# Loop semaphores that guard reuse across trips given a starting count of one, with their waits and precomputed wait values shifted to match

A Trainium2 kernel in raw Bass, reviewed for correctness before it was run.

## The reference

~~~python
import numpy as np
import jax
import jax.numpy as jnp
def _softmax(x, axis=-1):
    return jax.nn.softmax(x, axis=axis)
def _gelu(x):
    return jax.nn.gelu(x, approximate=True)
def _silu(x):
    return jax.nn.silu(x)
def _sigmoid(x):
    return jax.nn.sigmoid(x)
def _layernorm(x, axis=-1, eps=1e-05):
    m = jnp.mean(x, axis=axis, keepdims=True)
    v = jnp.var(x, axis=axis, keepdims=True)
    return (x - m) / jnp.sqrt(v + eps)
def _scatter_add(tgt, idx, src, axis=0):
    return tgt.at[idx].add(src)
def _segment_sum(src, seg, n):
    return jax.ops.segment_sum(src, seg, n)
kernel_name = 'mk_prb_d1_jaxref_r4_dbcecd'
def setup_inputs(seed: int=0):
    np.random.seed(seed)
    _w = jnp.asarray
    def _L0_attn_setup():
        import jax, jax.numpy as jnp
        import numpy as np
        B, L, D_IN, D_OUT, H, WIN = (1, 512, 256, 256, 16, 64)
        D_H = D_OUT // H
        key = jax.random.key(seed)
        ks = jax.random.split(key, 5)
        s = 0.02
        return {'x': jax.random.normal(ks[0], (B, L, D_IN), dtype=jnp.float32), 'Wq': jax.random.normal(ks[1], (D_IN, D_OUT), dtype=jnp.float32) * s, 'Wk': jax.random.normal(ks[2], (D_IN, D_OUT), dtype=jnp.float32) * s, 'Wv': jax.random.normal(ks[3], (D_IN, D_OUT), dtype=jnp.float32) * s, 'Wo': jax.random.normal(ks[4], (D_OUT, D_IN), dtype=jnp.float32) * s}
    _L0_attn_in = _L0_attn_setup()
    def _L0_ffn_setup():
        import jax, jax.numpy as jnp
        import numpy as np
        EPS = 1e-06
        LN_EPS = 1e-05
        def _absmean_core(W):
            gamma = jnp.mean(jnp.abs(W)) + EPS
            Ws = W / gamma
            Wq = jnp.sign(Ws) * jnp.minimum(jnp.round(jnp.abs(Ws)), 1.0)
            return (Wq, gamma)
        @jax.custom_vjp
        def absmean(W):
            return _absmean_core(W)[0]
        def _absmean_fwd(W):
            Wq, gamma = _absmean_core(W)
            return (Wq, gamma)
        def _absmean_bwd(gamma, g):
            return (g / gamma,)
        absmean.defvjp(_absmean_fwd, _absmean_bwd)
        def layernorm(x, w, b, eps=LN_EPS):
            mu = jnp.mean(x, axis=-1, keepdims=True)
            var = jnp.mean((x - mu) ** 2, axis=-1, keepdims=True)
            return (x - mu) * jax.lax.rsqrt(var + eps) * w + b
        key = jax.random.key(seed)
        k1, k2, k3 = jax.random.split(key, 3)
        d, h = (256, 1024)
        B, T = (8, 512)
        return {'x': jax.random.normal(k1, (B, T, d), jnp.float32), 'W_fc': jax.random.normal(k2, (h, d), jnp.float32), 'ln_w': jnp.ones((h,), jnp.float32), 'ln_b': jnp.zeros((h,), jnp.float32), 'W_proj': jax.random.normal(k3, (d, h), jnp.float32)}
    _L0_ffn_in = _L0_ffn_setup()
    _d = {'L0_attn_x': _L0_attn_in['x'], 'L0_attn_Wq': _L0_attn_in['Wq'], 'L0_attn_Wk': _L0_attn_in['Wk'], 'L0_attn_Wv': _L0_attn_in['Wv'], 'L0_attn_Wo': _L0_attn_in['Wo'], 'L0_ffn_W_fc': _L0_ffn_in['W_fc'], 'L0_ffn_ln_w': _L0_ffn_in['ln_w'], 'L0_ffn_ln_b': _L0_ffn_in['ln_b'], 'L0_ffn_W_proj': _L0_ffn_in['W_proj']}
    _x0 = _d['L0_attn_x']
    _d['L0_attn_x'] = jax.random.normal(jax.random.fold_in(jax.random.key(seed), 1), (8, 512, 256), dtype=_x0.dtype)
    del _x0
    return _d
def reference(L0_attn_x, L0_attn_Wq, L0_attn_Wk, L0_attn_Wv, L0_attn_Wo, L0_ffn_W_fc, L0_ffn_ln_w, L0_ffn_ln_b, L0_ffn_W_proj):
    def _L0_attn_ref(x, Wq, Wk, Wv, Wo):
        import jax, jax.numpy as jnp
        import numpy as np
        B, L, D_IN, D_OUT, H, WIN = (1, 512, 256, 256, 16, 64)
        D_H = D_OUT // H
        Bx, Lx, _ = x.shape
        W = min(WIN, Lx)
        scale = D_H ** (-0.5)
        def split_heads(t):
            return t.reshape(Bx, Lx, H, D_H).transpose(0, 2, 1, 3)
        q = split_heads(x @ Wq)
        k = split_heads(x @ Wk)
        v = split_heads(x @ Wv)
        offsets = jnp.arange(W) - (W - 1)
        idx = jnp.arange(Lx)[:, None] + offsets[None, :]
        invalid = idx < 0
        idx = jnp.clip(idx, 0, Lx - 1)
        k_win = jnp.take(k, idx, axis=2)
        v_win = jnp.take(v, idx, axis=2)
        scores = jnp.einsum('bhld,bhlwd->bhlw', q, k_win) * scale
        scores = jnp.where(invalid[None, None, :, :], -jnp.inf, scores)
        attn = jax.nn.softmax(scores, axis=-1)
        ctx = jnp.einsum('bhlw,bhlwd->bhld', attn, v_win)
        ctx = ctx.transpose(0, 2, 1, 3).reshape(Bx, Lx, D_OUT)
        return ctx @ Wo
    def _L0_ffn_ref(x, W_fc, ln_w, ln_b, W_proj):
        import jax, jax.numpy as jnp
        import numpy as np
        EPS = 1e-06
        LN_EPS = 1e-05
        def _absmean_core(W):
            gamma = jnp.mean(jnp.abs(W)) + EPS
            Ws = W / gamma
            Wq = jnp.sign(Ws) * jnp.minimum(jnp.round(jnp.abs(Ws)), 1.0)
            return (Wq, gamma)
        @jax.custom_vjp
        def absmean(W):
            return _absmean_core(W)[0]
        def _absmean_fwd(W):
            Wq, gamma = _absmean_core(W)
            return (Wq, gamma)
        def _absmean_bwd(gamma, g):
            return (g / gamma,)
        absmean.defvjp(_absmean_fwd, _absmean_bwd)
        def layernorm(x, w, b, eps=LN_EPS):
            mu = jnp.mean(x, axis=-1, keepdims=True)
            var = jnp.mean((x - mu) ** 2, axis=-1, keepdims=True)
            return (x - mu) * jax.lax.rsqrt(var + eps) * w + b
        h = jnp.einsum('btd,hd->bth', x, absmean(W_fc))
        h = jax.nn.gelu(h, approximate=False)
        h = layernorm(h, ln_w, ln_b)
        return jnp.einsum('bth,dh->btd', h, absmean(W_proj))
    x = L0_attn_x
    xn = _layernorm(x, axis=-1)
    x = x + _L0_attn_ref(xn, L0_attn_Wq, L0_attn_Wk, L0_attn_Wv, L0_attn_Wo) + _L0_ffn_ref(xn, L0_ffn_W_fc, L0_ffn_ln_w, L0_ffn_ln_b, L0_ffn_W_proj)
    return x
_drawn_inputs = setup_inputs
def setup_inputs(seed=0):
    import zlib
    import numpy as np
    out = dict(_drawn_inputs(seed))
    spreads = {'L0_ffn_ln_w': (1.0, 0.2), 'L0_ffn_ln_b': (0.0, 0.1)}
    factors = {'L0_attn_Wq': 8.0, 'L0_attn_Wk': 8.0, 'L0_attn_Wv': 8.0, 'L0_attn_Wo': 8.0}
    for name, (base, spread) in spreads.items():
        noise = np.random.default_rng([zlib.crc32(name.encode()), seed]).standard_normal(out[name].shape)
        drawn = base * np.exp(spread * noise) if base else spread * noise
        out[name] = jnp.asarray(drawn.astype(out[name].dtype))
    for name, factor in factors.items():
        out[name] = (out[name] * factor).astype(out[name].dtype)
    return out
~~~

## The kernel before

This version passed the check below.

~~~python
import concourse.bass as bass
from concourse import mybir
from contextlib import ExitStack
def attention_and_ternary_ffn(
    nc: bass.Bass,
    x: bass.AP,
    w_q: bass.AP,
    w_k: bass.AP,
    w_v: bass.AP,
    w_o: bass.AP,
    w_fc: bass.AP,
    ln_w: bass.AP,
    ln_b: bass.AP,
    w_proj: bass.AP,
    out: bass.AP,
):
    fp32 = mybir.dt.float32
    fp16 = mybir.dt.float16
    bf16 = mybir.dt.bfloat16
    u32 = mybir.dt.uint32
    ALU = mybir.AluOpType
    ACT = mybir.ActivationFunctionType
    AX = mybir.AxisListType
    P = 128
    NB, L, D = x.shape
    HID = w_fc.shape[1]
    H = 16
    DH = D // H
    W = 64
    NT = L // P
    KD = D // P
    NH = HID // P
    NF = NH // 2
    NJ = L // W
    NP = H // 2
    HALF = NJ // 2
    VC = 2 * DH + 1
    LN_EPS = 1e-5
    EPS = 1e-6
    NEG = -1e38
    SMALLEST = 2.0 ** -100
    ctx = ExitStack()
    with ctx:
        def sb(name, shape, dt):
            return ctx.enter_context(nc.sbuf_tensor(name, shape, dt))
        def sem(name):
            return ctx.enter_context(nc.semaphore(name))
        x_in = sb("x_in", [P, NT, D], fp32)
        w_raw = sb("w_raw", [P, 4, KD, D], fp32)
        w_hi = sb("w_hi", [P, 4, KD, D], fp16)
        w_lo = sb("w_lo", [P, 4, KD, D], fp16)
        fc_t = sb("fc_t", [P, KD, HID], fp16)
        proj_t = sb("proj_t", [P, NH, D], fp16)
        lnw = sb("lnw", [P, NH], fp32)
        lnb = sb("lnb", [P, NH], fp32)
        lnw_s = sb("lnw_s", [P, NH], fp32)
        red = sb("red", [P, 8], fp32)
        redall = sb("redall", [P, 8], fp32)
        pow2 = sb("pow2", [P, 5], fp32)
        inv2 = sb("inv2", [P, 5], fp32)
        theta = sb("theta", [P, 2], fp32)
        ntheta = sb("ntheta", [P, 2], fp32)
        exp_scale = sb("exp_scale", [P, 1], fp32)
        attn_scale = sb("attn_scale", [P, 1], fp32)
        crow = sb("crow", [1, 2 * D], fp32)
        csum = sb("csum", [P, 2, D], fp32)
        ident = sb("ident", [P, P], fp32)
        ones = sb("ones", [P, P], fp32)
        expo = sb("expo", [P, NT], fp32)
        onehot = sb("onehot", [P, P], bf16)
        mask_q = sb("mask_q", [P, 2, 4, P], bf16)
        mask_k = sb("mask_k", [P, 2, P], bf16)
        bn6 = sb("bn6", [P, NT, 6], fp32)
        mv = sb("mv", [P, NT, 2], fp32)
        veps = sb("veps", [P, NT], fp32)
        rstd = sb("rstd", [P, NT], fp32)
        xn = sb("xn", [P, NT, D], fp32)
        res = sb("res", [P, NT, D], fp32)
        xt_hi = sb("xt_hi", [P, KD, L], fp16)
        xt_lo = sb("xt_lo", [P, KD, L], fp16)
        qk_split = sb("qk_split", [P, 2, KD, 2, L], fp16)
        q_stack = sb("q_stack", [P, NP, NJ, P], fp16)
        k_stack = sb("k_stack", [P, NP, W + L], fp16)
        v_even = sb("v_even", [P, NT, NP, VC], fp32)
        v_odd = sb("v_odd", [P, NT, NP, VC], fp32)
        gel = sb("gel", [P, NF, 2, L], fp32)
        gsq = sb("gsq", [P, NF, 2, L], fp32)
        fc_raw = gel[:, 0:NF // 2].rearrange("p i a n -> p (i a n)").rearrange("p (k n) -> p k n", k=KD)
        proj_raw = gel[:, NF // 2:NF].rearrange("p i a n -> p (i a n)").rearrange("p (k n) -> p k n", k=NH)
        proj_t32 = gsq[:, 0:NF // 2].rearrange("p i a n -> p (i a n)").rearrange("p (k n) -> p k n", k=NH)
        below = gsq[:, NF // 2:NF].rearrange("p i a n -> p (i a n)").bitcast(fp16)[:, 0:NH * D]
        gsum = sb("gsum", [P, 2, 2, L], fp32)
        g_hi = sb("g_hi", [P, NH, L], fp16)
        g_lo = sb("g_lo", [P, NH, L], fp16)
        negmax = sb("negmax", [P, NJ, NP], fp32)
        mt = sb("mt", [4 * NP, 2, 3, P], bf16)
        mt_left = sb("mt_left", [4 * NP, 2, 2, P], fp32)
        shift = sb("shift", [P, NJ, NP * P], bf16)
        probs = sb("probs", [P, 3, NP, P], fp32)
        rden = sb("rden", [P, NJ, NP], fp32)
        ctxn = sb("ctxn", [P, NJ, NP, DH], fp32)
        ct_hi = sb("ct_hi", [P, 2, L], fp16)
        ct_lo = sb("ct_lo", [P, 2, L], fp16)
        moments = sb("moments", [P, NT, 2], fp32)
        msq = sb("msq", [P, NT], fp32)
        var2 = sb("var2", [P, NT], fp32)
        rstd2 = sb("rstd2", [P, NT], fp32)
        rs2 = sb("rs2", [P, NT], fp32)
        nrm2 = sb("nrm2", [P, NT], fp32)
        y_ffn = sb("y_ffn", [P, NT, D], fp32)
        y_out = sb("y_out", [P, NT, D], fp32)
        y_tmp = sb("y_tmp", [P, NT, D], fp32)
        scratch = nc.dram_tensor("qk_scratch", [2, 2, D, L], fp16, kind="Internal").ap()
        big = [ctx.enter_context(nc.psum_tensor(f"big{i}", [P, 2, 512], fp32)) for i in range(3)]
        small = [ctx.enter_context(nc.psum_tensor(f"small{i}", [P, 512], fp32)) for i in range(2)]
        PER = {}
        def event(name, per, unit=1):
            s = sem(name)
            PER[name] = (s, per * unit, unit)
            return name
        x_loaded = event("x_loaded", 1, 16)
        scratch_written = [event(f"scratch_written{s}", 2, 16) for s in range(2)]
        stacks_loaded = event("stacks_loaded", 16, 16)
        v_shifted = event("v_shifted", 2, 16)
        shift_loaded = [event(f"shift_loaded{h}", 3, 16) for h in range(2)]
        stored = event("stored", NT, 16)
        xt_done = event("xt_done", 1)
        qk_done = event("qk_done", 2)
        v_done = event("v_done", 1)
        fc_done = event("fc_done", NF)
        sa_done = event("sa_done", NJ)
        mt_done = event("mt_done", 2)
        mom_done = event("mom_done", 1)
        proj_done = event("proj_done", NT)
        st_done = event("st_done", NJ)
        pv_done = event("pv_done", NJ)
        ct_done = event("ct_done", 2)
        wo_done = event("wo_done", NT)
        xt_hi_ready = event("xt_hi_ready", 1)
        qk_hi_ready = event("qk_hi_ready", 2)
        v_ready = event("v_ready", 1)
        gelu_ready = event("gelu_ready", NF)
        square_ready = event("square_ready", NF)
        exp_ready = event("exp_ready", NJ)
        ct_hi_ready = event("ct_hi_ready", 2)
        xn_ready = event("xn_ready", 1)
        veps_ready = event("veps_ready", 1)
        xt_ready = event("xt_ready", 1)
        qk_ready = event("qk_ready", 2)
        g_hi_ready = event("g_hi_ready", NH)
        g_ready = event("g_ready", NH)
        max_ready = event("max_ready", NJ)
        mt_ready = event("mt_ready", 2)
        moments_ready = event("moments_ready", 1)
        var_ready = event("var_ready", 1)
        proj_added = event("proj_added", NT)
        ffn_ready = event("ffn_ready", NT)
        rden_ready = event("rden_ready", NJ)
        ctx_ready = event("ctx_ready", NJ)
        ct_ready = event("ct_ready", 2)
        y_ready = event("y_ready", NT)
        STEPS = 25
        dve_step = event("dve_step", STEPS)
        res_ready = event("res_ready", 1)
        rstd_ready = event("rstd_ready", 1)
        rstd2_ready = event("rstd2_ready", 1)
        SUMS = 2 * (NF - 1)
        sum_ready = event("sum_ready", SUMS)
        w_loaded = sem("w_loaded")
        fc_loaded = sem("fc_loaded")
        ln_loaded = sem("ln_loaded")
        pool_const = sem("pool_const")
        consts_ready = sem("consts_ready")
        dve_pre = sem("dve_pre")
        red_ready = sem("red_ready")
        red_done = sem("red_done")
        crow_done = sem("crow_done")
        crow_ready = sem("crow_ready")
        csum_done = sem("csum_done")
        weights_ready = sem("weights_ready")
        proj_t_ready = sem("proj_t_ready")
        csum_ready = sem("csum_ready")
        def wait(eng, b, name, n):
            s, per, unit = PER[name]
            eng.wait_ge(s, b * per + n * unit)
        def sig(name):
            return PER[name][0], PER[name][2]
        READ_OUT = {"xt": xt_ready, "qk": qk_ready, "v": v_ready, "fc": gelu_ready, "sa": max_ready,
                    "mt": mt_ready, "mom": moments_ready, "proj": proj_added, "st": exp_ready,
                    "pv": ctx_ready, "ct": ct_ready, "wo": y_ready}
        ORDER = [("xt", 0), ("qk", 0), ("qk", 1), ("v", 0), ("fc", 0), ("fc", 1), ("fc", 2), ("fc", 3),
                 ("sa", 0), ("sa", 1), ("sa", 2), ("sa", 3), ("mom", 0), ("proj", 0), ("mt", 0),
                 ("sa", 4), ("sa", 5), ("proj", 1), ("sa", 6), ("sa", 7), ("proj", 2), ("mt", 1),
                 ("st", 0), ("st", 1), ("proj", 3), ("st", 2), ("pv", 0), ("st", 3), ("pv", 1), ("st", 4), ("pv", 2),
                 ("st", 5), ("pv", 3), ("st", 6), ("pv", 4), ("ct", 0), ("st", 7), ("pv", 5), ("pv", 6),
                 ("pv", 7), ("ct", 1), ("wo", 0), ("wo", 1), ("wo", 2), ("wo", 3)]
        BIG = ("xt", "qk", "v", "fc", "sa", "st")
        slot, before = {}, {}
        for ring, kinds in ((big, True), (small, False)):
            jobs = [j for j in ORDER if (j[0] in BIG) == kinds]
            for i, j in enumerate(jobs):
                slot[j] = ring[i % len(ring)]
            for r in range(len(ring)):
                users = jobs[r::len(ring)]
                for i, j in enumerate(users):
                    before[j] = users[i - 1] if i else None
        def wait_slot(eng, b, job):
            prev = before[job]
            if prev is not None:
                wait(eng, b, READ_OUT[prev[0]], prev[1] + 1)
            else:
                last = [j for j in ORDER if slot[j] is slot[job]][-1]
                name = READ_OUT[last[0]]
                per, unit = PER[name][1] // PER[name][2], PER[name][2]
                eng.wait_ge(PER[name][0], b * per * unit if last[1] == per - 1 else b * per * unit)
        block = ctx.enter_context(nc.Block())
        @block.sync
        def _(sp):
            sp.dma_start(x_in[:], x[0].rearrange("(t p) d -> p t d", p=P)).then_inc(PER[x_loaded][0], 16)
            for i, w in enumerate((w_q, w_k, w_v, w_o)):
                sp.dma_start(w_raw[:, i], w.rearrange("(k p) n -> p k n", p=P)).then_inc(w_loaded, 16)
            sp.dma_start(lnw[:], ln_w).then_inc(ln_loaded, 16)
            sp.dma_start(lnb[:], ln_b).then_inc(ln_loaded, 16)
            sp.dma_start(fc_raw, w_fc.rearrange("(k p) n -> p k n", p=P)).then_inc(fc_loaded, 16)
            sp.dma_start(proj_raw, w_proj.rearrange("(k p) n -> p k n", p=P)).then_inc(fc_loaded, 16)
            sp.wait_ge(consts_ready, 1)
            with sp.Fori(0, NB) as b:
                nxt = (b + 1) % NB
                for v in (nxt * (L * D) * 4, b * (L * D) * 4, b * 2 + 1, b * 2 + 2, b + 1, b * 32 + 32,
                          b * NT + 1, b * NT + 2, b * NT + 3, b * NT + 4):
                    sp.compute_val(v)
                sp.wait_ge(PER[res_ready][0], b + 1)
                sp.wait_ge(PER[xn_ready][0], b + 1)
                sp.dma_start(x_in[:], x[nxt].rearrange("(t p) d -> p t d", p=P)).then_inc(PER[x_loaded][0], 16)
                for s in range(2):
                    for part, ready in enumerate((qk_hi_ready, qk_ready)):
                        sp.wait_ge(PER[ready][0], b * 2 + s + 1)
                        sp.dma_start(scratch[s, part].rearrange("(k p) n -> p k n", p=P),
                                     qk_split[:, s, :, part]).then_inc(PER[scratch_written[s]][0], 16)
                for s in range(2):
                    sp.wait_ge(PER[scratch_written[s]][0], b * 32 + 32)
                    for half in range(2):
                        for a in range(2):
                            for c in range(2):
                                r = half * 4 * DH + (a * 2 + c) * DH
                                part = a if s == 0 else c
                                src = scratch[s, part].rearrange("(u d i) n -> u d i n", u=2, d=DH)[half]
                                if s == 0:
                                    src = src.rearrange("d i (j q) -> d (i j) q", q=W)
                                    dst = q_stack[r:r + DH].rearrange("p i j (u q) -> p (i j) u q", u=2)[:, :, half]
                                else:
                                    dst = k_stack[r:r + DH, :, W:]
                                sp.dma_start(dst, src).then_inc(PER[stacks_loaded][0], 16)
                sp.wait_ge(PER[v_ready][0], b + 1)
                sp.dma_start(v_odd[0:W, 1:NT], v_even[W:P, 0:NT - 1]).then_inc(PER[v_shifted][0], 16)
                sp.dma_start(v_odd[W:P, :], v_even[0:W, :]).then_inc(PER[v_shifted][0], 16)
                for h in range(2):
                    sp.wait_ge(PER[mt_ready][0], b * 2 + h + 1)
                    for c in range(3):
                        sp.dma_start(shift[W + c:W + c + 1, h * HALF:(h + 1) * HALF, :], mt[:, h, c, :]).then_inc(
                            PER[shift_loaded[h]][0], 16)
                for t in range(NT):
                    sp.wait_ge(PER[y_ready][0], b * NT + t + 1)
                    sp.dma_start(out[b, t * P:(t + 1) * P, :], y_out[:, t]).then_inc(PER[stored][0], 16)
            sp.wait_ge(PER[stored][0], NB * NT * 16)
        @block.gpsimd
        def _(pool):
            g = nc.gpsimd
            steps = [0]
            def step(ins):
                steps[0] += 1
                ins.then_inc(pool_const, 1)
                pool.wait_ge(pool_const, steps[0])
            step(g.memset(ident[:], 0.0))
            step(g.memset(ones[:], 1.0))
            step(g.memset(expo[:], -0.5))
            step(g.memset(onehot[:], 0.0))
            step(g.memset(mask_q[:], 0.0))
            step(g.memset(mask_k[:], 0.0))
            step(g.affine_select(out=ident[:], in_=ident[:], compare_op=ALU.not_equal, fill=1.0, base=0,
                                 pattern=[[1, P]], channel_multiplier=-1))
            oh = onehot[:].rearrange("p (a q) -> p a q", q=W)
            step(g.affine_select(out=oh, in_=oh, compare_op=ALU.not_equal, fill=1.0, base=0,
                                 pattern=[[0, 2], [1, W]], channel_multiplier=-1))
            for m in (mask_q[0:W].rearrange("p f u k -> p (f u) k"), mask_k[0:W]):
                n = m.shape[1]
                step(g.affine_select(out=m, in_=m, compare_op=ALU.is_gt, fill=NEG, base=0,
                                     pattern=[[0, n], [1, P]], channel_multiplier=-1))
                step(g.affine_select(out=m, in_=m, compare_op=ALU.is_ge, fill=NEG, base=W,
                                     pattern=[[0, n], [-1, P]], channel_multiplier=1))
            step(g.memset(mask_q[0:W, 1, :, 0:W], NEG))
            step(g.memset(mask_k[0:W, 1, 0:W], NEG))
            step(g.memset(mask_k[W:W + 3, :, :], 1.0))
            step(g.memset(shift[:].bitcast(u32), 0))
            sh = shift[:].rearrange("p j (u q) -> p (j u) q", q=W)
            step(g.affine_select(out=sh, in_=sh, compare_op=ALU.not_equal, fill=1.0, base=0,
                                 pattern=[[0, NJ * H], [1, W]], channel_multiplier=-1))
            step(g.memset(q_stack[:].bitcast(u32), 0))
            step(g.memset(k_stack[:, :, 0:W].bitcast(u32), 0))
            step(g.memset(v_odd[0:W, 0], 0.0))
            g.memset(v_even[:, :, :, 2 * DH:], 1.0).then_inc(consts_ready, 1)
            pool.wait_ge(red_ready, 1)
            g.partition_all_reduce(redall[:, 0:5], red[:, 0:5], P, bass.bass_isa.ReduceOp.max).then_inc(red_done, 1)
            g.partition_all_reduce(redall[:, 5:7], red[:, 5:7], P, bass.bass_isa.ReduceOp.add).then_inc(red_done, 1)
            pool.wait_ge(PER[veps_ready][0], 1)
            g.tensor_tensor(rstd[:], veps[:], expo[:], ALU.pow).then_inc(*sig(rstd_ready))
            pool.wait_ge(csum_ready, 1)
            with pool.Fori(0, NB) as b:
                for v in (b * NT, b * NF + 2, b * NF + 3, b * NF + 4, b * SUMS, b * SUMS + 1, b * SUMS + 2,
                          b * SUMS + 3, b * SUMS + 4, b + 2):
                    pool.compute_val(v)
                pool.wait_ge(PER[x_loaded][0], b * 16 + 16)
                pool.wait_ge(PER[proj_added][0], b * NT)
                g.tensor_tensor(res[:], x_in[:], csum[:, 1:2, :].broadcast_to([P, NT, D]), ALU.add).then_inc(
                    *sig(res_ready))
                for i in range(1, NF):
                    for kind, src, ready in ((0, gel, gelu_ready), (1, gsq, square_ready)):
                        pool.wait_ge(PER[ready][0], b * NF + i + 1)
                        if i > 1:
                            pool.wait_ge(PER[sum_ready][0], b * SUMS + 2 * (i - 1) + kind - 1)
                        first = src[:, 0] if i == 1 else gsum[:, kind]
                        g.tensor_tensor(gsum[:, kind], first, src[:, i], ALU.add).then_inc(*sig(sum_ready))
                pool.wait_ge(PER[var_ready][0], b + 1)
                g.tensor_tensor(rstd2[:], var2[:], expo[:], ALU.pow).then_inc(*sig(rstd2_ready))
                pool.wait_ge(PER[veps_ready][0], b + 2)
                g.tensor_tensor(rstd[:], veps[:], expo[:], ALU.pow).then_inc(*sig(rstd_ready))
        @block.scalar
        def _(act):
            s = nc.scalar
            with act.Fori(0, NB) as b:
                wait(act, b, xt_done, 1)
                s.activation(xt_hi[:], slot["xt", 0][:], ACT.Copy).then_inc(*sig(xt_hi_ready))
                for i in range(2):
                    wait(act, b, qk_done, i + 1)
                    s.activation(qk_split[:, i, :, 0, :], slot["qk", i][:], ACT.Copy).then_inc(*sig(qk_hi_ready))
                wait(act, b, v_done, 1)
                s.activation(v_even[:, :, :, 0:2 * DH],
                             slot["v", 0][:].rearrange("p k (t i d) -> p (k t) i d", i=NP, d=2 * DH),
                             ACT.Copy).then_inc(*sig(v_ready))
                for i in range(NF):
                    wait(act, b, fc_done, i + 1)
                    s.activation(gel[:, i], slot["fc", i][:], ACT.Gelu).then_inc(*sig(gelu_ready))
                    wait(act, b, gelu_ready, i + 1)
                    s.activation(gsq[:, i], gel[:, i], ACT.Square).then_inc(*sig(square_ready))
                def exp(j):
                    wait(act, b, st_done, j + 1)
                    if j >= 3:
                        wait(act, b, pv_done, j - 2)
                    s.activation(probs[:, j % 3], slot["st", j][:].rearrange("p a (u n) -> p (a u) n", n=P),
                                 ACT.Exp, scale=exp_scale[:, 0:1]).then_inc(*sig(exp_ready))
                def ct(h):
                    wait(act, b, ct_done, h + 1)
                    s.activation(ct_hi[:].rearrange("p u (j q) -> p j u q", q=W)[:, h * HALF:(h + 1) * HALF],
                                 slot["ct", h][:].rearrange("p (j u q) -> p j u q", u=2, q=W),
                                 ACT.Copy).then_inc(*sig(ct_hi_ready))
                for j in range(NJ):
                    exp(j)
                    if j == 6:
                        ct(0)
                ct(1)
        @block.vector
        def _(dve):
            v = nc.vector
            pre = [0]
            def link_pre(ins):
                pre[0] += 1
                ins.then_inc(dve_pre, 1)
                dve.wait_ge(dve_pre, pre[0])
            def statistics(link):
                for t in range(NT):
                    last = v.bn_stats(bn6[:, t], x_in[:, t])
                link(last)
                v.memset(veps[:], 0.0)
                for t in range(NT):
                    last = v.bn_aggr(mv[:, t], bn6[:, t])
                link(last)
                v.tensor_scalar(veps[:], mv[:, :, 1], LN_EPS, None, ALU.add).then_inc(*sig(veps_ready))
            def normalize():
                for t in range(NT):
                    last = v.tensor_scalar(xn[:, t], x_in[:, t], mv[:, t, 0:1], rstd[:, t:t + 1],
                                           ALU.subtract, ALU.mult)
                last.then_inc(*sig(xn_ready))
            dve.wait_ge(PER[x_loaded][0], 16)
            statistics(link_pre)
            dve.wait_ge(w_loaded, 64)
            v.tensor_reduce(red[:, 0:4], w_raw[:].rearrange("p a k n -> p a (k n)"), AX.X, ALU.max,
                            apply_absolute_value=True)
            dve.wait_ge(ln_loaded, 32)
            v.tensor_reduce(red[:, 4:5], lnw[:], AX.X, ALU.max, apply_absolute_value=True)
            dve.wait_ge(fc_loaded, 32)
            v.tensor_reduce(red[:, 5:6], fc_raw.rearrange("p k n -> p (k n)"), AX.X, ALU.add,
                            apply_absolute_value=True)
            v.tensor_reduce(red[:, 6:7], proj_raw.rearrange("p k n -> p (k n)"), AX.X, ALU.add,
                            apply_absolute_value=True).then_inc(red_ready, 1)
            dve.wait_ge(PER[rstd_ready][0], 1)
            normalize()
            dve.wait_ge(red_done, 2)
            link_pre(v.tensor_scalar(red[:, 0:5], redall[:, 0:5], SMALLEST, None, ALU.max))
            link_pre(v.tensor_scalar(pow2[:].bitcast(u32), red[:, 0:5].bitcast(u32), 0x7F800000, None,
                                     ALU.bitwise_and))
            v.reciprocal(inv2[:], pow2[:])
            link_pre(v.tensor_scalar(red[:, 5:7], redall[:, 5:7], 1.0 / (D * HID), EPS, ALU.mult, ALU.add))
            v.tensor_scalar(theta[:], red[:, 5:7], 0.5, None, ALU.mult)
            v.tensor_scalar(ntheta[:], red[:, 5:7], -0.5, None, ALU.mult)
            v.tensor_scalar(exp_scale[:], pow2[:, 0:1], pow2[:, 1:2], DH ** -0.5, ALU.mult, ALU.mult)
            link_pre(v.tensor_scalar(attn_scale[:], pow2[:, 2:3], pow2[:, 3:4], None, ALU.mult))
            for i in range(4):
                last = v.tensor_scalar(w_hi[:, i], w_raw[:, i], inv2[:, i:i + 1], None, ALU.mult)
            link_pre(last)
            for i in range(4):
                last = v.scalar_tensor_tensor(out=w_lo[:, i], in0=w_raw[:, i], scalar=inv2[:, i:i + 1],
                                              in1=w_hi[:, i], op0=ALU.mult, op1=ALU.subtract)
            v.tensor_scalar(lnw_s[:], lnw[:], inv2[:, 4:5], None, ALU.mult)
            bl = below.rearrange("p (k n) -> p k n", k=KD)
            link_pre(v.tensor_scalar(bl, fc_raw, ntheta[:, 0:1], None, ALU.is_lt))
            link_pre(v.scalar_tensor_tensor(out=fc_t[:], in0=fc_raw, scalar=theta[:, 0:1], in1=bl,
                                            op0=ALU.is_gt, op1=ALU.subtract))
            bl = below.rearrange("p (k n) -> p k n", k=NH)
            link_pre(v.tensor_scalar(bl, proj_raw, ntheta[:, 1:2], None, ALU.is_lt))
            v.scalar_tensor_tensor(out=proj_t32, in0=proj_raw, scalar=theta[:, 1:2], in1=bl,
                                   op0=ALU.is_gt, op1=ALU.subtract).then_inc(proj_t_ready, 1)
            dve.wait_ge(proj_t_ready, 1)
            v.tensor_copy(proj_t[:], proj_t32).then_inc(weights_ready, 1)
            dve.wait_ge(crow_done, 1)
            v.tensor_copy(crow[:], small[0][0:1, :]).then_inc(crow_ready, 1)
            dve.wait_ge(csum_done, 1)
            v.tensor_copy(csum[:].rearrange("p a n -> p (a n)"), small[1][:]).then_inc(csum_ready, 1)
            with dve.Fori(0, NB) as b:
                n_step = [0]
                def link(ins):
                    n_step[0] += 1
                    ins.then_inc(*sig(dve_step))
                    wait(dve, b, dve_step, n_step[0])
                wait(dve, b, xt_hi_ready, 1)
                v.tensor_tensor(xt_lo[:], slot["xt", 0][:], xt_hi[:], ALU.subtract).then_inc(*sig(xt_ready))
                for i in range(2):
                    wait(dve, b, qk_hi_ready, i + 1)
                    v.tensor_tensor(qk_split[:, i, :, 1, :], slot["qk", i][:], qk_split[:, i, :, 0, :],
                                    ALU.subtract).then_inc(*sig(qk_ready))
                def split_gelu(i):
                    wait(dve, b, gelu_ready, i + 1)
                    for a in range(2):
                        v.tensor_scalar(g_hi[:, 2 * i + a], gel[:, i, a], lnw_s[:, 2 * i + a:2 * i + a + 1], None,
                                        ALU.mult).then_inc(*sig(g_hi_ready))
                    for a in range(2):
                        wait(dve, b, g_hi_ready, 2 * i + a + 1)
                        v.scalar_tensor_tensor(out=g_lo[:, 2 * i + a], in0=gel[:, i, a],
                                               scalar=lnw_s[:, 2 * i + a:2 * i + a + 1], in1=g_hi[:, 2 * i + a],
                                               op0=ALU.mult, op1=ALU.subtract).then_inc(*sig(g_ready))
                def maximum(j):
                    wait(dve, b, sa_done, j + 1)
                    v.tensor_reduce(negmax[:, j], slot["sa", j][:].rearrange("p a (u k) -> p (a u) k", k=P),
                                    AX.X, ALU.max, negate=True).then_inc(*sig(max_ready))
                def split_maxima(h):
                    wait(dve, b, mt_done, h + 1)
                    row = slot["mt", h][0:4 * NP, 0:P]
                    link(v.tensor_copy(mt[:, h, 0], row))
                    link(v.tensor_tensor(mt_left[:, h, 0], row, mt[:, h, 0], ALU.subtract))
                    link(v.tensor_copy(mt[:, h, 1], mt_left[:, h, 0]))
                    v.tensor_tensor(mt[:, h, 2], mt_left[:, h, 0], mt[:, h, 1], ALU.subtract).then_inc(*sig(mt_ready))
                def hidden_moments():
                    wait(dve, b, mom_done, 1)
                    v.tensor_scalar(moments[:], slot["mom", 0][:, 0:2 * NT].rearrange("p (t a) -> p t a", a=2),
                                    1.0 / HID, None, ALU.mult).then_inc(*sig(moments_ready))
                    wait(dve, b, moments_ready, 1)
                    link(v.tensor_tensor(msq[:], moments[:, :, 0], moments[:, :, 0], ALU.mult))
                    link(v.tensor_tensor(var2[:], moments[:, :, 1], msq[:], ALU.subtract))
                    v.tensor_scalar(var2[:], var2[:], 0.0, LN_EPS, ALU.max, ALU.add).then_inc(*sig(var_ready))
                def hidden_scales():
                    wait(dve, b, rstd2_ready, 1)
                    v.tensor_scalar(rs2[:], rstd2[:], pow2[:, 4:5], None, ALU.mult)
                    link(v.scalar_tensor_tensor(out=nrm2[:], in0=moments[:, :, 0], scalar=-1.0, in1=rstd2[:],
                                                op0=ALU.mult, op1=ALU.mult))
                def add_projection(t):
                    wait(dve, b, proj_done, t + 1)
                    if t == 0:
                        wait(dve, b, res_ready, 1)
                    v.scalar_tensor_tensor(out=y_tmp[:, t], in0=slot["proj", t][:, 0:D], scalar=rs2[:, t:t + 1],
                                           in1=res[:, t], op0=ALU.mult, op1=ALU.add).then_inc(*sig(proj_added))
                    wait(dve, b, proj_added, t + 1)
                    v.scalar_tensor_tensor(out=y_ffn[:, t], in0=csum[:, 0], scalar=nrm2[:, t:t + 1],
                                           in1=y_tmp[:, t], op0=ALU.mult, op1=ALU.add).then_inc(*sig(ffn_ready))
                def scale_context(j):
                    wait(dve, b, pv_done, j + 1)
                    pv = slot["pv", j][:, 0:NP * VC].rearrange("p (u c) -> p u c", c=VC)
                    v.reciprocal(rden[:, j], pv[:, :, 2 * DH]).then_inc(*sig(rden_ready))
                    wait(dve, b, rden_ready, j + 1)
                    for a in range(2):
                        part = slice(a * W, (a + 1) * W)
                        last = v.tensor_tensor(ctxn[part, j], pv[part, :, a * DH:(a + 1) * DH],
                                               rden[part, j].unsqueeze(2).broadcast_to([W, NP, DH]), ALU.mult)
                    last.then_inc(*sig(ctx_ready))
                def context_lo(h):
                    wait(dve, b, ct_hi_ready, h + 1)
                    v.tensor_tensor(ct_lo[:].rearrange("p u (j q) -> p j u q", q=W)[:, h * HALF:(h + 1) * HALF],
                                    slot["ct", h][:].rearrange("p (j u q) -> p j u q", u=2, q=W),
                                    ct_hi[:].rearrange("p u (j q) -> p j u q", q=W)[:, h * HALF:(h + 1) * HALF],
                                    ALU.subtract).then_inc(*sig(ct_ready))
                def add_attention(t):
                    wait(dve, b, wo_done, t + 1)
                    if t == 0:
                        dve.wait_ge(PER[stored][0], b * NT * 16)
                        wait(dve, b, ffn_ready, NT)
                    v.scalar_tensor_tensor(out=y_out[:, t], in0=slot["wo", t][:, 0:D], scalar=attn_scale[:, 0:1],
                                           in1=y_ffn[:, t], op0=ALU.mult, op1=ALU.add).then_inc(*sig(y_ready))
                for i in range(NF):
                    split_gelu(i)
                for j in range(4):
                    maximum(j)
                hidden_moments()
                split_maxima(0)
                maximum(4)
                maximum(5)
                hidden_scales()
                add_projection(0)
                add_projection(1)
                maximum(6)
                maximum(7)
                add_projection(2)
                split_maxima(1)
                add_projection(3)
                dve.wait_ge(PER[x_loaded][0], b * 16 + 32)
                statistics(link)
                scale_context(0)
                scale_context(1)
                dve.wait_ge(PER[rstd_ready][0], b + 2)
                wait(dve, b, xt_done, 1)
                normalize()
                for j in range(2, NJ):
                    scale_context(j)
                    if j == 5:
                        context_lo(0)
                context_lo(1)
                for t in range(NT):
                    add_attention(t)
                while n_step[0] < STEPS:
                    link(v.tensor_copy(msq[:, 0:1], rden[:, 0, 0:1]))
        @block.tensor
        def _(pe):
            mm = nc.tensor.matmul
            PARTS = ((0, 0), (0, 1), (1, 0))
            pe.wait_ge(consts_ready, 1)
            pe.wait_ge(proj_t_ready, 1)
            for c, vec in enumerate((lnw, lnb)):
                for i in range(NH):
                    last = mm(small[0][0:1, c * D:(c + 1) * D], vec[:, i:i + 1], proj_t32[:, i],
                              start=(i == 0), stop=(i == NH - 1))
            last.then_inc(crow_done, 1)
            pe.wait_ge(crow_ready, 1)
            mm(small[1][:], ones[0:1, :], crow[:], start=True, stop=True).then_inc(csum_done, 1)
            pe.wait_ge(csum_ready, 1)
            pe.wait_ge(weights_ready, 1)
            with pe.Fori(0, NB) as b:
                xt = (xt_hi, xt_lo)
                wt = (w_hi, w_lo)
                gt = (g_hi, g_lo)
                cts = (ct_hi, ct_lo)
                def job(kind, n):
                    ps = slot[kind, n]
                    wait_slot(pe, b, (kind, n))
                    if kind == "xt":
                        pe.wait_ge(PER[xn_ready][0], b + 1)
                        for k in range(KD):
                            for t in range(NT):
                                last = nc.tensor.transpose(ps[:, k, t * P:(t + 1) * P], xn[:, t, k * P:(k + 1) * P],
                                                           ident[:])
                        last.then_inc(*sig(xt_done))
                    elif kind == "qk":
                        if n == 0:
                            wait(pe, b, xt_ready, 1)
                        for m in range(KD):
                            i = 0
                            for k in range(KD):
                                for pw, px in PARTS:
                                    last = mm(ps[:, m], wt[pw][:, n, k, m * P:(m + 1) * P], xt[px][:, k],
                                              start=(i == 0), stop=(i == 3 * KD - 1))
                                    i += 1
                        last.then_inc(*sig(qk_done))
                    elif kind == "v":
                        for t in range(NT):
                            i = 0
                            for k in range(KD):
                                for px, pw in PARTS:
                                    last = mm(ps[:, t // 2, (t % 2) * D:(t % 2 + 1) * D],
                                              xt[px][:, k, t * P:(t + 1) * P], wt[pw][:, 2, k],
                                              start=(i == 0), stop=(i == 3 * KD - 1))
                                    i += 1
                        last.then_inc(*sig(v_done))
                    elif kind == "fc":
                        for a in range(2):
                            m = 2 * n + a
                            i = 0
                            for k in range(KD):
                                for px in range(2):
                                    last = mm(ps[:, a], fc_t[:, k, m * P:(m + 1) * P], xt[px][:, k],
                                              start=(i == 0), stop=(i == 2 * KD - 1))
                                    i += 1
                        last.then_inc(*sig(fc_done))
                    elif kind == "sa":
                        if n == 0:
                            wait(pe, b, stacks_loaded, 16)
                        for a in range(2):
                            mm(ps[:, a], onehot[:], mask_q[:, 1 if n == 0 else 0].rearrange("p u k -> p (u k)"),
                               start=True, stop=False)
                            for u in range(4):
                                i = a * 4 + u
                                last = mm(ps[:, a, u * P:(u + 1) * P],
                                          q_stack[:, i, n],
                                          k_stack[:, i, n * W:n * W + P], start=False, stop=(u == 3))
                        last.then_inc(*sig(sa_done))
                    elif kind == "mt":
                        wait(pe, b, max_ready, (n + 1) * HALF)
                        nc.tensor.transpose(ps[0:4 * NP, 0:P],
                                            negmax[:, n * HALF:(n + 1) * HALF].rearrange("p j u -> p (j u)"),
                                            ident[:]).then_inc(*sig(mt_done))
                    elif kind == "st":
                        if n % HALF == 0:
                            wait(pe, b, shift_loaded[n // HALF], 3)
                        for a in range(2):
                            mm(ps[:, a], mask_k[:, 1 if n == 0 else 0], shift[:, n, a * 512:(a + 1) * 512],
                               start=True, stop=False)
                            for u in range(4):
                                i = a * 4 + u
                                last = mm(ps[:, a, u * P:(u + 1) * P], k_stack[:, i, n * W:n * W + P],
                                          q_stack[:, i, n],
                                          start=False, stop=(u == 3))
                        last.then_inc(*sig(st_done))
                    elif kind == "mom":
                        wait(pe, b, sum_ready, SUMS)
                        for t in range(NT):
                            for c in range(2):
                                for a in range(2):
                                    last = mm(ps[:, 2 * t + c:2 * t + c + 1], gsum[:, c, a, t * P:(t + 1) * P],
                                              ones[:, 0:1], start=(a == 0), stop=(a == 1))
                        last.then_inc(*sig(mom_done))
                    elif kind == "proj":
                        if n == 0:
                            wait(pe, b, g_ready, NH)
                        for i in range(NH):
                            for pg in range(2):
                                last = mm(ps[:, 0:D], gt[pg][:, i, n * P:(n + 1) * P], proj_t[:, i],
                                          start=(i == 0 and pg == 0), stop=(i == NH - 1 and pg == 1))
                        last.then_inc(*sig(proj_done))
                    elif kind == "pv":
                        wait(pe, b, exp_ready, n + 1)
                        if n == 0:
                            wait(pe, b, v_shifted, 2)
                        vals = v_odd[:, n // 2] if n % 2 == 0 else v_even[:, n // 2]
                        for i in range(NP):
                            last = mm(ps[:, i * VC:(i + 1) * VC], probs[:, n % 3, i], vals[:, i],
                                      start=True, stop=True)
                        last.then_inc(*sig(pv_done))
                    elif kind == "ct":
                        wait(pe, b, ctx_ready, (n + 1) * HALF)
                        for i in range(HALF):
                            last = nc.tensor.transpose(ps[:, i * P:(i + 1) * P],
                                                       ctxn[:, n * HALF + i].rearrange("p u d -> p (u d)"), ident[:])
                        last.then_inc(*sig(ct_done))
                    elif kind == "wo":
                        wait(pe, b, ct_ready, n // 2 + 1)
                        i = 0
                        for u in range(2):
                            for pc, pw in PARTS:
                                last = mm(ps[:, 0:D], cts[pc][:, u, n * P:(n + 1) * P], wt[pw][:, 3, u],
                                          start=(i == 0), stop=(i == 5))
                                i += 1
                        last.then_inc(*sig(wo_done))
                for kind, n in ORDER:
                    job(kind, n)
_OUT_SHAPE = (8, 512, 256)
def kernel(**inputs):
    import numpy as _np
    import concourse.bacc as _bacc
    from concourse.bass_utils import run_bass_kernel_spmd as _run
    f = {k: _np.asarray(v) for k, v in inputs.items()}
    w_o = f["L0_attn_Wo"]
    def by_pair(w):
        return w.reshape(256, 8, 2, 16).transpose(0, 2, 3, 1).reshape(256, 256)
    laid = {
        "x": f["L0_attn_x"],
        "w_q": by_pair(f["L0_attn_Wq"]),
        "w_k": by_pair(f["L0_attn_Wk"]),
        "w_v": f["L0_attn_Wv"],
        "w_o": w_o.reshape(8, 2, 16, 256).transpose(1, 0, 2, 3).reshape(256, 256),
        "w_fc": f["L0_ffn_W_fc"].T,
        "ln_w": f["L0_ffn_ln_w"].reshape(8, 128).T,
        "ln_b": f["L0_ffn_ln_b"].reshape(8, 128).T,
        "w_proj": f["L0_ffn_W_proj"].T,
    }
    nc = _bacc.Bacc("TRN2", target_bir_lowering=False, num_devices=1)
    arrays, args = {}, []
    for name, a in laid.items():
        a = _np.ascontiguousarray(a)
        arrays[f"in_{name}"] = a
        args.append(nc.dram_tensor(f"in_{name}", a.shape, mybir.dt.from_np(a.dtype), kind="ExternalInput").ap())
    args.append(nc.dram_tensor("out_0", _OUT_SHAPE, mybir.dt.float32, kind="ExternalOutput").ap())
    attention_and_ternary_ffn(nc, *args)
    r = _run(nc, [arrays], core_ids=[0])
    return r.results[0]["out_0"]
~~~

## The change

Four semaphores (`exp_ready`, `y_ready`, `proj_added`, `stored`) are waited on in a trip for everything the previous trip did, which needed the bare value `b * per`. The change gives each of them one increment before its loop and adds one to every wait on it. The cross-trip waits then use `b * per + 1`, a value that other waits of the same engine often need too, and the ordering stays the same. The lists passed to `compute_val` on SP and Pool are brought into line with the new values.

~~~diff
--- before.py
+++ after.py
@@ -113,8 +113,9 @@
         scratch = nc.dram_tensor("qk_scratch", [2, 2, D, L], fp16, kind="Internal").ap()
         big = [ctx.enter_context(nc.psum_tensor(f"big{i}", [P, 2, 512], fp32)) for i in range(3)]
         small = [ctx.enter_context(nc.psum_tensor(f"small{i}", [P, 512], fp32)) for i in range(2)]
         PER = {}
+        AHEAD = ("exp_ready", "y_ready", "proj_added", "stored")
         def event(name, per, unit=1):
             s = sem(name)
             PER[name] = (s, per * unit, unit)
             return name
@@ -181,9 +182,9 @@
         proj_t_ready = sem("proj_t_ready")
         csum_ready = sem("csum_ready")
         def wait(eng, b, name, n):
             s, per, unit = PER[name]
-            eng.wait_ge(s, b * per + n * unit)
+            eng.wait_ge(s, b * per + (n * unit + (name in AHEAD)))
         def sig(name):
             return PER[name][0], PER[name][2]
         READ_OUT = {"xt": xt_ready, "qk": qk_ready, "v": v_ready, "fc": gelu_ready, "sa": max_ready,
                     "mt": mt_ready, "mom": moments_ready, "proj": proj_added, "st": exp_ready,
@@ -209,11 +210,10 @@
             if prev is not None:
                 wait(eng, b, READ_OUT[prev[0]], prev[1] + 1)
             else:
                 last = [j for j in ORDER if slot[j] is slot[job]][-1]
-                name = READ_OUT[last[0]]
-                per, unit = PER[name][1] // PER[name][2], PER[name][2]
-                eng.wait_ge(PER[name][0], b * per * unit if last[1] == per - 1 else b * per * unit)
+                assert READ_OUT[last[0]] in AHEAD
+                wait(eng, b, READ_OUT[last[0]], 0)
         block = ctx.enter_context(nc.Block())
         @block.sync
         def _(sp):
             sp.dma_start(x_in[:], x[0].rearrange("(t p) d -> p t d", p=P)).then_inc(PER[x_loaded][0], 16)
@@ -223,12 +223,13 @@
             sp.dma_start(lnb[:], ln_b).then_inc(ln_loaded, 16)
             sp.dma_start(fc_raw, w_fc.rearrange("(k p) n -> p k n", p=P)).then_inc(fc_loaded, 16)
             sp.dma_start(proj_raw, w_proj.rearrange("(k p) n -> p k n", p=P)).then_inc(fc_loaded, 16)
             sp.wait_ge(consts_ready, 1)
+            sp.sem_inc(PER[stored][0], 1)
             with sp.Fori(0, NB) as b:
                 nxt = (b + 1) % NB
                 for v in (nxt * (L * D) * 4, b * (L * D) * 4, b * 2 + 1, b * 2 + 2, b + 1, b * 32 + 32,
-                          b * NT + 1, b * NT + 2, b * NT + 3, b * NT + 4):
+                          b * NT + 2, b * NT + 3, b * NT + 4, b * NT + 5):
                     sp.compute_val(v)
                 sp.wait_ge(PER[res_ready][0], b + 1)
                 sp.wait_ge(PER[xn_ready][0], b + 1)
                 sp.dma_start(x_in[:], x[nxt].rearrange("(t p) d -> p t d", p=P)).then_inc(PER[x_loaded][0], 16)
@@ -259,11 +260,11 @@
                     for c in range(3):
                         sp.dma_start(shift[W + c:W + c + 1, h * HALF:(h + 1) * HALF, :], mt[:, h, c, :]).then_inc(
                             PER[shift_loaded[h]][0], 16)
                 for t in range(NT):
-                    sp.wait_ge(PER[y_ready][0], b * NT + t + 1)
+                    wait(sp, b, y_ready, t + 1)
                     sp.dma_start(out[b, t * P:(t + 1) * P, :], y_out[:, t]).then_inc(PER[stored][0], 16)
-            sp.wait_ge(PER[stored][0], NB * NT * 16)
+            sp.wait_ge(PER[stored][0], NB * NT * 16 + 1)
         @block.gpsimd
         def _(pool):
             g = nc.gpsimd
             steps = [0]
@@ -305,13 +306,13 @@
             pool.wait_ge(PER[veps_ready][0], 1)
             g.tensor_tensor(rstd[:], veps[:], expo[:], ALU.pow).then_inc(*sig(rstd_ready))
             pool.wait_ge(csum_ready, 1)
             with pool.Fori(0, NB) as b:
-                for v in (b * NT, b * NF + 2, b * NF + 3, b * NF + 4, b * SUMS, b * SUMS + 1, b * SUMS + 2,
+                for v in (b * 16 + 16, b + 1, b * NT + 1, b * NF + 2, b * NF + 3, b * NF + 4, b * SUMS + 1, b * SUMS + 2,
                           b * SUMS + 3, b * SUMS + 4, b + 2):
                     pool.compute_val(v)
                 pool.wait_ge(PER[x_loaded][0], b * 16 + 16)
-                pool.wait_ge(PER[proj_added][0], b * NT)
+                wait(pool, b, proj_added, 0)
                 g.tensor_tensor(res[:], x_in[:], csum[:, 1:2, :].broadcast_to([P, NT, D]), ALU.add).then_inc(
                     *sig(res_ready))
                 for i in range(1, NF):
                     for kind, src, ready in ((0, gel, gelu_ready), (1, gsq, square_ready)):
@@ -326,8 +327,9 @@
                 g.tensor_tensor(rstd[:], veps[:], expo[:], ALU.pow).then_inc(*sig(rstd_ready))
         @block.scalar
         def _(act):
             s = nc.scalar
+            act.sem_inc(PER[exp_ready][0], 1)
             with act.Fori(0, NB) as b:
                 wait(act, b, xt_done, 1)
                 s.activation(xt_hi[:], slot["xt", 0][:], ACT.Copy).then_inc(*sig(xt_hi_ready))
                 for i in range(2):
@@ -424,8 +426,10 @@
             dve.wait_ge(crow_done, 1)
             v.tensor_copy(crow[:], small[0][0:1, :]).then_inc(crow_ready, 1)
             dve.wait_ge(csum_done, 1)
             v.tensor_copy(csum[:].rearrange("p a n -> p (a n)"), small[1][:]).then_inc(csum_ready, 1)
+            dve.sem_inc(PER[y_ready][0], 1)
+            dve.sem_inc(PER[proj_added][0], 1)
             with dve.Fori(0, NB) as b:
                 n_step = [0]
                 def link(ins):
                     n_step[0] += 1
@@ -498,9 +502,9 @@
                                     ALU.subtract).then_inc(*sig(ct_ready))
                 def add_attention(t):
                     wait(dve, b, wo_done, t + 1)
                     if t == 0:
-                        dve.wait_ge(PER[stored][0], b * NT * 16)
+                        wait(dve, b, stored, 0)
                         wait(dve, b, ffn_ready, NT)
                     v.scalar_tensor_tensor(out=y_out[:, t], in0=slot["wo", t][:, 0:D], scalar=attn_scale[:, 0:1],
                                            in1=y_ffn[:, t], op0=ALU.mult, op1=ALU.add).then_inc(*sig(y_ready))
                 for i in range(NF):
~~~

## The check

The check is the build for the chip, then a run in the instruction-level simulator with its race detector on. The run must end, and the outputs must be finite and agree with the reference within bounds. The ways it can end:

A. it passes
B. a data race: two accesses to the same memory (SBUF, PSUM or DRAM) that nothing orders, a PSUM bank conflict among them
C. a semaphore race: a wait that different increments can meet, or an increment or clear that is not ordered with a wait and can change what the wait sees
D. deadlock or hang: instructions wait on each other for ever, whether the build finds the cycle, the simulator stops, or the run times out
E. NaN or inf turns up in an output or on the way
F. wrong values: finite, but they differ from the reference by more than the check allows
G. a read of memory that was never written or still holds another tile's data, or an access out of bounds
H. the build refuses the kernel: no space, an operand or instruction that the hardware rules do not allow, or a check of the builder such as low-precision accumulation
I. the chip stops the program with an error

## The review, before the run

The arithmetic, data layout and instruction order of the compute are untouched. The risk lies in the four shifted semaphores: every wait must move by one, and each starting increment must run before any engine needs it.

**Complete shift.** All uses of the four names were traced.
- `exp_ready` is waited on only by PE, in "pv" and in `wait_slot`, both through `wait`.
- `y_ready` is waited on by SP, now `wait(sp, b, y_ready, t + 1)`, and by PE through `wait_slot`.
- `proj_added` is waited on by DVE and PE through `wait`, and by Pool, now `wait(pool, b, proj_added, 0)`.
- `stored` is waited on by DVE, now `wait(dve, b, stored, 0)`, and at the end by SP with `NB * NT * 16 + 1`.

No direct `wait_ge` with an old value remains.

**Counts.**
- `exp_ready`: 1 + 8b at the start of trip b. The first slot user waits for 8b+1, so all eight exps of the previous trip are done. "pv" n waits for 8b+n+2, which is exp n.
- `y_ready`: 1 + 4b. SP waits for 4b+2 to 4b+5, matching `b * NT + 2` to `b * NT + 5` in the list.
- `proj_added`: Pool waits for 4b+1 before it rewrites `res`, so all four additions of the previous trip have read it. DVE's own waits are 4b+2 to 4b+5.
- `stored`: 1 + 64b. DVE waits for exactly 64b+1. No store of trip b can be in flight then, because SP issues it only after `y_ready` of that trip. A partly finished store therefore cannot stand in for a missing one. The last wait is 8·4·16+1 = 513, the exact total.

**Slot assertion.** The big ring has 24 jobs on three slots, so its last users are ("st", 5), 6 and 7, read out by `exp_ready`. The small ring has 21 jobs on two slots, so its last users are ("wo", 3) and ("wo", 2), read out by `y_ready`. The assertion holds. The old conditional had the same value on both branches, so nothing is lost.

**Deadlock on trip 0.** ACT raises `exp_ready` as its first instruction. SP raises `stored` after `consts_ready`, which Pool signals before its loop. DVE raises `y_ready` and `proj_added` after its preamble. That preamble needs only SP's, Pool's and PE's preambles (`x_loaded`, `w_loaded`, `ln_loaded`, `fc_loaded`, `red_done`, `rstd_ready`, `crow_done`, `csum_done`). No preamble waits for a loop, so there is no cycle.

**Early sequencer increment.** `dve.sem_inc` may run before the `csum` copy completes. It releases nothing unsafe: PE and Pool both pass `wait_ge(csum_ready, 1)` before their loops, so `small[1]` and `csum` are protected. The old waits were for zero on that trip anyway.

**Semaphore order.** Each compute semaphore is raised by one engine's sequencer and then by instructions that engine issues later, so the increments are ordered. For `stored`, SP raises it and then issues the DMAs.

**Precomputed values.** Pool now lists 11 values: `b * 16 + 16`, `b + 1`, `b * NT + 1`, three for `NF`, four for `SUMS` and `b + 2`. These are exactly the values the loop waits on; the dropped `b * SUMS` was unused. The two additions were computed at their waits before, so register pressure hardly changes. On PE the sets move from 0..8 to 1..9 and from 0..4 to 1..5, the same size. DVE gains `b * 4 + 5`, used once.

**Least trust.** `sp.sem_inc(PER[stored][0], 1)` puts a single increment on a DMA semaphore. The Trainium skill's page "DMA: Bandwidth & Descriptors" advises a dedicated semaphore that is zero at first DMA use and is waited on in multiples of 16. A strict builder or race-detector check could object. By value and order the waits are exact, and the DMAs still increment by 16, so the mechanism itself is not broken.

Chances: A 85%, B 2%, C 5%, D 2%, E 0.5%, F 1%, G 0.5%, H 3%, I 1%.

Forecast: A

## The result

The version passed the check.

## Which parts matter

Each of these was run through the same check:

- the change without its part at lines 185 to 215 (from `eng.wait_ge(s, b * per + n * unit)`) of the kernel before: failed with a data race ("PsumBankConflict: PSUM bank conflict (core 0): DVE READ(small1) and the earlier PE WRITE(small1) both use PSUM bank 7, partitions 0-31, and nothing orders them: the earlier instruction is PE instruction #214 and engine DVE is only synchronized with PE instructions through #198. Two engines may not access one 2048-byte PSUM bank within the same 32-partition quadrant at the same time, reads included and whether or not their bytes overlap (here partitions 0-127 on PE and 0-127 on DVE): the bank is one single-ported RAM per partition and the hardware does no")
- the change without its part at lines 263 to 309 (from `sp.wait_ge(PER[y_ready][0], b * NT + t + 1)`) of the kernel before: read memory that it had not written, or went out of bounds ("RuntimeError: Attempt to read data for sbuf tensor y_out (id: 65) accessed memory that's uninitialized")
- the change without its part at lines 428 to 502 (from `with dve.Fori(0, NB) as b:`) of the kernel before: deadlocked ("DeadlockException: Deadlock detected! / simulate(): machine quiescent with 35 timeline(s) still parked — deadlock: /   core 0 I-101: parked on SemWait { wait: SyncWait { sync_type: semaphore, id: 144, ant_name: Some("res_ready"), wait_mode: sem_ge_reg, wait_value: None, wait_reg: Some("SP_tmp_68") }, receive_overhead_ns: 0 }")

## Why

The change holds because each of the four semaphores gained exactly one increment and every wait on it moved by exactly one. The three left-out runs each break that balance; the third removes two starting increments and also puts back DVE's unshifted `stored` wait.

**The helper.** `eng.wait_ge(s, b * per + (n * unit + (name in AHEAD)))` moves all waits on the four names made through `wait`, including PE's slot waits on them. Without the part at lines 185 to 215 the starting increments stay but these waits do not move.
- In the small ring, `("proj", 1)` follows `("proj", 0)` on `small1`, so PE waits for `proj_added` of one.
- On trip 0 the starting increment alone meets that wait, and PE may write `small1` before DVE has read projection 0.
- The run reported this kind of conflict: "DVE READ(small1) and the earlier PE WRITE(small1) both use PSUM bank 7".
- The numbers fit. Counting only matmuls and transposes from one: preamble 17, xt 8, qk 24, v 24, fc 32, four sa 40, mom 16, proj 16, mt 1, two more sa 20. That makes 198, the figure to which DVE was synchronized through `maximum(5)`. The next 16, `("proj", 1)`, end at 214. This numbering rule is inferred.
- With the shift, PE waits for 4b+2, which only `add_projection(0)` of trip b can complete.

**The direct waits.** `wait(sp, b, y_ready, t + 1)` replaces a wait that bypassed the helper. Without the part at lines 263 to 309, SP waits for `b * NT + t + 1`. On trip 0 with t = 0 that is 1, which `dve.sem_inc(PER[y_ready][0], 1)` already gives. The first store can then read `y_out` before DVE writes it. The run stopped on `y_out` with "accessed memory that's uninitialized". In the full version SP waits for 2, which needs `add_attention(0)`.

Pool's `wait(pool, b, proj_added, 0)` replaces another wait that bypassed the helper. The old `b * NT` would be 4 on trip 1, reachable with the starting one and three additions. That wait by itself would then no longer cover the fourth addition's read of `res`. Pool is still held back by another order: at the end of trip 0 it waits for `veps_ready` of 2, which DVE raises in `statistics`, after `add_projection(3)` has waited for the fourth addition. This is worked out from the code; alone it was not run.

**The starting increments.** Without the part at lines 428 to 502, `y_ready` and `proj_added` start at zero while their waits are shifted. In code order on trip 0:
- Pool's wait for `proj_added` of 1 stands before the addition into `res` that raises `res_ready`.
- SP's wait for `res_ready` stands before its stack loads.
- PE's `("sa", 0)` waits for `stacks_loaded`.
- DVE's `maximum(0)` waits for `sa_done`, and stands before `add_projection(0)`, the first raiser of `proj_added`.

So Pool waits for DVE, DVE for PE, PE for SP and SP for Pool. The run showed a deadlock with a wait on `res_ready` in register `SP_tmp_68`. In the full version `dve.sem_inc(PER[proj_added][0], 1)` opens Pool's wait. It stands before DVE's loop, whose preamble needs only other preambles.

**Trip boundaries.** The first slot users wait for `exp_ready` of 8b+1 or `y_ready` of 4b+1: the full count of the earlier trips plus one. `assert READ_OUT[last[0]] in AHEAD` checks that the slots' last readers are among the shifted names. `stored` is 64b+1 at DVE's reuse of `y_out` and 513 at the end.

**Not settled.** The parts were removed as groups, so no run isolates `act.sem_inc`, `sp.sem_inc`, the final 513 wait, DVE's `stored` wait or Pool's `proj_added` wait. Whether the edited `compute_val` lists are needed was not run by itself. No run shows a gain in speed or registers.

## On a chip

No chip run is shown. The Trainium skill's page "DMA: Bandwidth & Descriptors" says a DMA semaphore must be 0 at first DMA use and be waited on in multiples of 16, while the code starts `stored` at 1 and waits for 64b+1 and 513; whether the chip tolerates this is left open.

## The review in hindsight

The review was right. The step that decided it was listing every wait on the four names and closing with "No direct `wait_ge` with an old value remains." The left-out runs confirm that this was the right question: unshifted helper waits gave the PSUM conflict, and restoring a part with SP's old `y_ready` wait gave the uninitialised read.

Its second deciding step was the trip 0 argument, that "No preamble waits for a loop, so there is no cycle." Removing the part that holds the DVE increments produced the deadlock that those increments prevent.

It gave least trust to `sp.sem_inc(PER[stored][0], 1)` because of the DMA semaphore rule. The check accepted that line, and no run left it out alone, so the doubt stays open for a chip. There is no real flaw in the reasoning.

## What to carry to other kernels

When a semaphore is given a starting count, list every wait on it, both those through a helper and those written as direct `wait_ge`, and confirm that each moved by the same amount. A wait left behind can pass one count early, and a starting increment left out can deadlock the first trip; the runs showed both. Then check on trip 0 that each starting increment stands in code that depends on no loop body. On a DMA semaphore, also compare the new count with the skill's rule of zero at first use and waits in multiples of 16.
